# A change to a kernel

A Trainium2 kernel in Tile for eight cores. Each change is traced through the code before it is run; then its result is given, and at the end why.

## The inputs

From the reference program:

~~~python
kernel_name = 'mk_adj_preln_d1_adj_512_30dd0a'
_drawn_inputs = setup_float32
def setup_float32(seed: int = 0):
    np.random.seed(seed)
    _w = jnp.asarray
    def _rec_inputs():
        import jax
        import jax.numpy as jnp
        _gk = jax.random.key(0)
        x = -0.0002928 + 1 * jax.random.normal(jax.random.fold_in(_gk, 1), (16, 1024, 512), jnp.float32)
        _a = jax.random.bernoulli(jax.random.fold_in(_gk, 2), 0.03125, (1024, 1024))
        _af = _a.astype(jnp.float32)
        adj = _af
        return x, adj
    x, adj = _rec_inputs()
    def _L0_gnn_setup():
        import jax, jax.numpy as jnp
        import numpy as np
        B, N, D, H = (4, 2048, 512, 8)
        HD = D // H
        key = jax.random.key(0)
        ks = jax.random.split(key, 10)
        x = jax.random.normal(ks[0], (B, N, D), dtype=jnp.float32)
        adj = (jax.random.uniform(ks[1], (N, N)) < 0.1).astype(jnp.float32)
        s = 1.0 / np.sqrt(D)
        Wq = jax.random.normal(ks[2], (D, D), dtype=jnp.float32) * s
        Wk = jax.random.normal(ks[3], (D, D), dtype=jnp.float32) * s
        Wv = jax.random.normal(ks[4], (D, D), dtype=jnp.float32) * s
        Wo = jax.random.normal(ks[5], (D, D), dtype=jnp.float32) * s
        bq = jnp.zeros((D,), jnp.float32)
        bk = jnp.zeros((D,), jnp.float32)
        bv = jnp.zeros((D,), jnp.float32)
        bo = jnp.zeros((D,), jnp.float32)
        return {'x': x, 'adj': adj, 'Wq': Wq, 'bq': bq, 'Wk': Wk, 'bk': bk, 'Wv': Wv, 'bv': bv, 'Wo': Wo, 'bo': bo}
    _L0_gnn_all = _L0_gnn_setup()
    _L0_gnn_in = {k: v for k, v in _L0_gnn_all.items() if k in ('Wq', 'bq', 'Wk', 'bk', 'Wv', 'bv', 'Wo', 'bo', )}
    del _L0_gnn_all
    return {
        "x": x,
        "adj": adj,
        "L0_gnn_Wq": _L0_gnn_in["Wq"],
        "L0_gnn_bq": _L0_gnn_in["bq"],
        "L0_gnn_Wk": _L0_gnn_in["Wk"],
        "L0_gnn_bk": _L0_gnn_in["bk"],
        "L0_gnn_Wv": _L0_gnn_in["Wv"],
        "L0_gnn_bv": _L0_gnn_in["bv"],
        "L0_gnn_Wo": _L0_gnn_in["Wo"],
        "L0_gnn_bo": _L0_gnn_in["bo"],
    }
def setup_float32(seed=0):
    import zlib
    import numpy as np
    out = dict(_drawn_inputs(seed))
    spreads = {'L0_gnn_bq': (0.0, 0.8),
     'L0_gnn_bk': (0.0, 0.8),
     'L0_gnn_bv': (0.0, 0.1),
     'L0_gnn_bo': (0.0, 0.1)}
    factors = {}
    for name, (base, spread) in spreads.items():
        noise = np.random.default_rng([zlib.crc32(name.encode()), seed]).standard_normal(out[name].shape)
        drawn = base * np.exp(spread * noise) if base else spread * noise
        out[name] = jnp.asarray(drawn.astype(out[name].dtype))
    for name, factor in factors.items():
        out[name] = (out[name] * factor).astype(out[name].dtype)
    return out
def setup_inputs():
    return {k: jnp.asarray(v).astype(jnp.bfloat16) for k, v in setup_float32(0).items()}
~~~

## The kernel

This version passes the check below. Parts that the changes do not touch are left out, as marked.

~~~python
import heapq
from contextlib import ExitStack
from concourse import bass, mybir
from concourse.libnrt import PhysicalAddress, get_dma_mask_from_physical, logical_to_physical_core_id
from concourse.masks import make_identity
AF = mybir.ActivationFunctionType
ALU = mybir.AluOpType
F32 = mybir.dt.float32
BF = mybir.dt.bfloat16
ET = mybir.EngineType
P = 128
H = 8
D = 512
N = 1024
GROUP = [list(range(8))]
def input_shard_spec():
    return {}
SHIFT = 40.0
SUM_MAX = 2.0 ** -25
SUM_MIN = 1e-27
TINY = 1e-36
SHIFT_DUE = {
    ('v', 0, 0): 10.93, ('xb', 5): 64.84, ('t', 1, 1): 10.55, ('xb', 12): 30.62, ('k', 0, 3, 0): -43.45,
    ('av', 3, 3, 0): -47.14, ('bvb',): 19.21, ('pw', 6): 19.94, ('t', 3, 0): -13.06, ('av', 2, 3, 0): -41.85,
    ('v', 0, 7): -8.41, ('q', 1, 3, 0): 0.07, ('t', 1, 0): -1.9, ('av', 0, 0, 1): -22.88, ('q', 0, 3, 0): 9.99,
    ('hn', 1, 7): 12.26, ('q', 0, 1, 1): 15.78, ('k', 1, 1, 0): -12.28, ('o', 14): -1.49, ('st', 1): 22.46,
    ('xb', 3): 9.43, ('av', 1, 1, 1): 12.84, ('t', 2, 1): -29.69, ('v', 0, 3): -11.38, ('v', 1, 1): -23.68,
    ('q', 0, 3, 1): 8.45, ('xb', 4): 22.41, ('av', 0, 3, 0): 14.27, ('t', 1, 2): 8.42, ('o', 5): -58.02,
    ('t', 5, 0): -21.05, ('av', 5, 2, 0): 22.54, ('v', 1, 5): 0.76, ('xb', 6): -13.46, ('av', 2, 1, 0): -2.4,
    ('xb', 0): -38.62, ('q', 1, 1, 1): -5.84, ('xb', 1): -68.34, ('hn', 1, 2): -2.47, ('pw', 7): -48.23,
    ('t', 4, 0): -20.84, ('q', 0, 0, 1): 17.77, ('v', 0, 4): 12.63, ('q', 1, 1, 0): -39.87, ('pw', 5): -13.96,
    ('st', 7): 70.47, ('k', 1, 0, 1): -16.86, ('st', 6): 18.08, ('k', 1, 1, 1): -4.26, ('av', 1, 2, 1): 6.19,
    ('st', 3): 70.98, ('q', 0, 2, 0): -7.48, ('v', 0, 5): 0.42, ('k', 1, 0, 0): -3.39, ('t', 6, 0): 39.43,
    ('q', 1, 0, 0): -26.65, ('av', 1, 1, 0): -12.32, ('pw', 1): 46.24, ('pw', 2): -8.67, ('v', 0, 6): 1.25,
    ('av', 1, 0, 0): -12.82, ('av', 6, 2, 0): -9.63, ('o', 2): -8.13, ('v', 1, 7): -2.55, ('hn', 1, 4): -75.78,
    ('av', 4, 0, 0): -26.14, ('q', 0, 2, 1): 12.13, ('sq',): -30.56, ('v', 0, 1): -44.46, ('av', 0, 0, 0): 10.36,
    ('k', 0, 2, 1): 8.92, ('av', 2, 0, 0): -1.92, ('av', 0, 1, 1): 4.9, ('st', 2): -26.47, ('xb', 2): -21.77,
    ('t', 1, 3): 3.38, ('av', 1, 3, 1): -72.42, ('k', 0, 2, 0): 10.73, ('xb', 15): -56.38, ('k', 0, 1, 1): 17.03,
    ('q', 1, 3, 1): 10.65, ('o', 9): 33.97, ('xb', 11): -15.19, ('h', 0, 3): -19.8, ('t', 0, 3): -14.09,
    ('av', 4, 2, 0): -16.84, ('av', 1, 2, 0): 0.1, ('xb', 7): -53.54, ('o', 10): -14.98, ('av', 0, 3, 1): -62.17,
    ('t', 0, 1): 14.89, ('v', 1, 2): 12.28, ('o', 3): -45.73, ('h', 0, 2): -8.13, ('o', 0): 16.61,
    ('av', 2, 2, 0): -2.01, ('av', 3, 0, 0): 0.06, ('v', 1, 0): 6.44, ('bias',): -2.39, ('rows',): 58.66,
    ('av', 1, 0, 1): -2.8, ('xb', 9): -46.66, ('t', 4, 1): -22.76, ('xb', 10): -7.9, ('st', 4): -40.39,
    ('o', 11): 56.55, ('av', 3, 1, 0): 18.55, ('k', 1, 3, 1): 2.3, ('q', 0, 1, 0): 20.52, ('st', 5): -26.62,
    ('av', 1, 3, 0): -3.54, ('v', 1, 3): 10.39, ('hn', 1, 3): 15.76, ('av', 4, 3, 0): 30.22, ('hn', 1, 0): -15.78,
    ('o', 12): -18.01, ('cc',): 42.43, ('o', 1): 1.82, ('k', 1, 2, 0): 4.38, ('o', 15): -71.86, ('pw', 4): 26.34,
    ('t', 2, 0): 22.22, ('av', 0, 2, 0): 4.56, ('t', 3, 1): -3.09, ('k', 0, 3, 1): 5.85, ('av', 0, 2, 1): -3.16,
    ('q', 1, 2, 1): 12.5, ('o', 6): -66.97, ('k', 0, 1, 0): 17.9, ('o', 13): 18.54, ('o', 7): -10.99,
    ('xb', 8): 32.42, ('adj_ok',): -8.77, ('t', 0, 0): 20.96, ('pw', 3): -8.55, ('av', 5, 0, 0): 35.62,
    ('st', 0): -28.45, ('o', 8): 26.5, ('xb', 13): 99.29, ('k', 0, 0, 1): -24.14, ('av', 3, 2, 0): 17.84,
    ('pw', 0): 52.86, ('hn', 1, 1): 35.79, ('v', 0, 2): -33.94, ('av', 6, 0, 0): 34.57, ('hn', 1, 5): 41.15,
    ('hn', 1, 6): 65.79, ('v', 1, 4): 1.09, ('o', 4): -20.09, ('k', 1, 3, 0): -6.53, ('av', 4, 1, 0): -57.32,
    ('xb', 14): 61.69, ('v', 1, 6): 9.88, ('t', 0, 2): 17.83, ('q', 1, 0, 1): 15.86, ('k', 1, 2, 1): 0.85,
    ('q', 1, 2, 0): 5.03, ('av', 0, 1, 0): 2.83,
}
class Job:
    def __init__(self, key, due, deps, parts, evac, engines):
        self.key, self.due, self.deps, self.parts, self.evac, self.engines = key, due, deps, list(parts), evac, engines
        self.at = None
class Planner:
    LAT = 180
    AHEAD = 300
    SLACK = 8
    LOW = 500
    HOLD = 200
    RUSH = 24
    SLOTS = 3
    WSLOTS = 2
    def __init__(self, start, done, nt, s_deps, s_emit, e_emit, m_emit, pt_free, jobs, side, ptn, m_slow):
        self.done, self.nt, self.s_deps, self.s_emit, self.e_emit, self.m_emit = done, nt, s_deps, s_emit, e_emit, m_emit
        for j in jobs:
            j.due += SHIFT_DUE.get(j.key, 0)
        self.pt_free, self.jobs, self.ptn = pt_free, sorted(jobs, key=lambda j: j.due), ptn
        self.side = [(x[0], x[1] + SHIFT_DUE.get(x[5], 0)) + x[2:] for x in side]
        self.free = dict(start)
        self.m_slow = m_slow
        self.plan = []
        self.evacs = []
        self.wrel = []
        self.cur = None
        self.s_mode = False
        self.ns = self.ne = 0
        self.masks = []
        self.times = []
    def ready(self, keys, t):
        for k in keys:
            if self.done.get(k, 1e18) > t:
                return False
        return True
    def can(self, j, t):
        if j.at is None:
            at = 0
            for k in j.deps:
                x = self.done.get(k)
                if x is None:
                    return False
                at = max(at, x)
            j.at = at
        return j.at <= t
    def put(self, eng, t, dur, fn, key=None, lat=None):
        self.plan.append((t, len(self.plan), fn))
        self.free[eng] = t + dur
        heapq.heappush(self.times, t + dur)
        if key is not None:
            self.done[key] = t + dur + (self.LAT if lat is None else lat)
            heapq.heappush(self.times, self.done[key])
    def s_free(self, n, t):
        return n < self.nt and (n < self.SLOTS or self.done.get(("E", n - self.SLOTS), 1e18) <= t) \
            and self.ready(self.s_deps(n), t)
    def pe(self, t):
        n = self.ns
        late = False
        if n < self.nt - self.RUSH:
            for j in self.jobs:
                if j.due + self.SLACK >= n:
                    break
                if self.can(j, t):
# ... lines 118 to 126 left out
        elif self.s_mode and not late and n < self.nt and self.ready(self.s_deps(n), t) \
                and self.done.get(("E", n - self.SLOTS), 1e18) <= t + self.HOLD:
            return False
        if self.cur is None:
            if len(self.wrel) >= self.WSLOTS and not self.ready([self.wrel[-self.WSLOTS]], t):
                return False
            for j in self.jobs:
                if self.can(j, t):
                    self.cur = j
                    self.jobs.remove(j)
                    if j.engines:
                        self.wrel.append(j.key)
                    break
            else:
# ... lines 141 to 143 left out
        last = not j.parts
        self.put("PE", t, cost + 109 * self.s_mode, fn, ("P",) + j.key if last else None)
        self.s_mode = False
        if last:
            if j.engines:
                self.evacs.append(j)
            else:
                self.done[j.key] = t + cost
            self.cur = None
        return True
    def evac(self, eng, t):
        for j in self.evacs:
            if eng in j.engines and self.ready([("P",) + j.key], t):
                self.evacs.remove(j)
                self.put(eng, t, j.engines[eng], lambda: j.evac(eng), j.key)
                return True
        return False
    def act(self, t):
# ... lines 162 to 165 left out
        if x is not None and (x[1] <= n or n == self.ns):
            return self.take(x, t)
        if n < self.ns and self.ready([("S", n)], t) and (n < self.ptn or self.ready(self.pt_free(n - self.ptn), t)):
            self.put("ACT", t, 904, lambda: self.e_emit(n), ("E", n))
            self.masks.append(n)
# ... lines 171 to 173 left out
    def other(self, eng, t):
        return min((x for x in self.side if x[0] == eng and self.ready(x[2], t)), key=lambda x: x[1], default=None)
    def take(self, x, t):
        self.side.remove(x)
        self.put(x[0], t, x[3], x[4], x[5], x[6])
        return True
    def dve(self, t):
        if self.evac("DVE", t):
            return True
        if any("DVE" in j.engines and self.done[("P",) + j.key] < t + self.AHEAD for j in self.evacs):
            return False
        m = next((n for n in self.masks if self.ready([("E", n), ("adj", n)], t)), None)
# ... lines 186 to 193 left out
    def pool(self, t):
        x = self.other("POOL", t)
        if x is not None:
            return self.take(x, t)
        m = next((n for n in self.masks if self.m_slow(n) and self.ready([("E", n), ("adj", n)], t)), None)
        if m is not None:
            self.masks.remove(m)
            self.put("POOL", t, 2073, lambda: self.m_emit(m, "POOL"), ("M", m))
            return True
        return False
# ... lines 204 to 207 left out
        step = {"ACT": self.act, "DVE": self.dve, "POOL": self.pool, "PE": self.pe}
# ... lines 209 to 219 left out
def exact_softmax_path(tc, ins, out, bad):
    nc = tc.nc
    x, adj = ins["x"], ins["adj"]
    with tc.If(bad != 0):
        with tc.sbuf_pool(name="fc", bufs=1) as fc, tc.sbuf_pool(name="fw", bufs=2) as fw, \
                tc.psum_pool(name="fs", bufs=2) as fs, tc.psum_pool(name="fm", bufs=2) as fm:
            idn = fc.tile([P, P], BF, name="f_idn")
            make_identity(nc, idn[:])
            mhalf = fc.tile([P, 1], F32, name="f_mhalf")
            nc.gpsimd.memset(mhalf[:], -0.5)
            W = {}
            bias = {}
            for n in "qkvo":
                W[n] = fc.tile([P, 4, D], BF, name=f"f_W{n}")
                nc.sync.dma_start(out=W[n][:], in_=ins[f"L0_gnn_W{n}"][:, :].rearrange("(c p) d -> p c d", p=P))
                bias[n] = fc.tile([P, D], BF, name=f"f_b{n}")
                nc.sync.dma_start(out=bias[n][:], in_=ins[f"L0_gnn_b{n}"][:].partition_broadcast(P))
            neg = fc.tile([P, 8, N], F32, name="f_neg")
            for i in range(8):
                ab = fw.tile([P, N], BF, name="f_ab", tag="f_p")
# ... lines 240 to 242 left out
            xt = fc.tile([P, 8, D], BF, name="f_xt")
            hT = fc.tile([P, 4, N], BF, name="f_hT")
            qT = fc.tile([P, 4, N], BF, name="f_qT")
            kT = fc.tile([P, 4, N], BF, name="f_kT")
            V = fc.tile([P, 8, D], BF, name="f_V")
            def flip(dst, src, n):
                w = fm.tile([P, 1024], BF, name="f_w", tag="f_w")
                for c in range(n):
                    nc.tensor.transpose(w[:, c * P:(c + 1) * P], src[:, c * P:(c + 1) * P], idn[:])
                nc.scalar.copy(dst, w[:, 0:n * P].rearrange("p (c k) -> p c k", c=n))
            def linear(n, i):
                w = fm.tile([P, D], F32, name="f_w", tag="f_w")
                for c in range(4):
                    nc.tensor.matmul(w[:], hT[:, c, i * P:(i + 1) * P], W[n][:, c, :], start=(c == 0), stop=(c == 3))
                return w
            with tc.For_i(0, 16, 1) as bi:
                nc.sync.dma_start(out=xt[:], in_=x[bass.ds(bi, 1), :, :].rearrange("o (t p) d -> p (o t) d", p=P))
                for i in range(8):
                    st = fw.tile([P, 6], F32, name="f_st")
                    mv = fw.tile([P, 2], F32, name="f_mv")
                    hn = fw.tile([P, D], BF, name="f_hn")
                    nc.vector.bn_stats(st[:], xt[:, i, :])
                    nc.vector.bn_aggr(mv[:], st[:])
                    nc.vector.tensor_scalar(mv[:, 1:2], mv[:, 1:2], 1e-5, None, ALU.add)
                    nc.gpsimd.tensor_tensor(mv[:, 1:2], mv[:, 1:2], mhalf[:], ALU.pow)
                    nc.vector.tensor_scalar(hn[:], xt[:, i, :], mv[:, 0:1], mv[:, 1:2], ALU.subtract, ALU.mult)
                    nc.vector.tensor_scalar(hn[:], hn[:], 0.0, None, ALU.max)
                    flip(hT[:, :, i * P:(i + 1) * P], hn, 4)
                for i in range(8):
                    for n, dst in (("q", qT), ("k", kT)):
                        r = fw.tile([P, D], BF, name="f_r", tag="f_hn")
                        nc.vector.tensor_tensor(r[:], linear(n, i)[:], bias[n][:], ALU.add)
                        flip(dst[:, :, i * P:(i + 1) * P], r, 4)
                    nc.vector.tensor_tensor(V[:, i, :], linear("v", i)[:], bias["v"][:], ALU.add)
                for i in range(8):
                    at = fw.tile([P, D], BF, name="f_at")
                    for h in range(H):
                        rows, c = slice(64 * (h % 2), 64 * (h % 2) + 64), h // 2
                        s = fs.tile([P, N], F32, name="f_s")
                        for j in range(2):
                            nc.tensor.matmul(s[:, j * 512:j * 512 + 512], qT[rows, c, i * P:(i + 1) * P],
                                             kT[rows, c, j * 512:j * 512 + 512], start=True, stop=True)
                        sc = fw.tile([P, N], F32, name="f_sc")
                        nc.vector.scalar_tensor_tensor(sc[:], s[:], 0.125, neg[:, i, :], ALU.mult, ALU.add)
                        nm = fw.tile([P, 1], F32, name="f_nm")
                        nc.vector.tensor_reduce(nm[:], sc[:], mybir.AxisListType.X, ALU.max)
                        nc.vector.tensor_scalar(sc[:], sc[:], nm[:], None, ALU.subtract)
                        z = fw.tile([P, 1], F32, name="f_z")
                        p = fw.tile([P, N], BF, name="f_p", tag="f_p")
                        nc.scalar.activation(p[:], sc[:], AF.Exp, accum_out=z[:])
                        pT = fw.tile([P, 8, P], BF, name="f_pT")
                        flip(pT[:], p, 8)
                        o = fm.tile([P, 64], F32, name="f_o", tag="f_w")
# ... lines 296 to 298 left out
                        nc.vector.reciprocal(z[:], z[:])
                        nc.vector.tensor_scalar(at[:, h * 64:h * 64 + 64], o[:], z[:], None, ALU.mult)
                    aT = fw.tile([P, 4, P], BF, name="f_aT")
                    flip(aT[:], at, 4)
                    w = fm.tile([P, D], F32, name="f_w", tag="f_w")
                    for c in range(4):
                        nc.tensor.matmul(w[:], aT[:, c, :], W["o"][:, c, :], start=(c == 0), stop=(c == 3))
                    xb = fw.tile([P, D], F32, name="f_xb")
                    nc.gpsimd.tensor_tensor(xb[:], xt[:, i, :], bias["o"][:], ALU.add)
                    r = fw.tile([P, D], BF, name="f_res")
                    nc.vector.tensor_tensor(r[:], w[:], xb[:], ALU.add)
                    nc.sync.dma_start(out=out[bass.ds(bi, 1), i * P:(i + 1) * P, :].rearrange("o p d -> p (o d)"), in_=r[:])
def kernel(tc, ins, outs):
# ... lines 312 to 314 left out
    NE = 17
    ND = 12
    WARM = 80
    with ExitStack() as es0:
        flg = es0.enter_context(tc.sbuf_pool(name="flg", bufs=1))
        badi = flg.tile([1, 1], mybir.dt.int32, name="badi")
        fast_path(tc, ins, out, units, NE, ND, WARM, badi)
        bad = nc.values_load(badi[0:1, 0:1], min_val=0, max_val=P)
        exact_softmax_path(tc, ins, out, bad)
def fast_path(tc, ins, out, units, NE, ND, WARM, badi):
    nc = tc.nc
    x, adj = ins["x"], ins["adj"]
    with ExitStack() as es:
        cst = es.enter_context(tc.sbuf_pool(name="cst", bufs=1))
        big = es.enter_context(tc.sbuf_pool(name="big", bufs=1))
        ptp = es.enter_context(tc.sbuf_pool(name="ptp", bufs=10))
        drp = es.enter_context(tc.tile_pool(name="drp", bufs=1, space=bass.MemoryType.DRAM))
        wk = es.enter_context(tc.sbuf_pool(name="wk", bufs=4))
        sps = es.enter_context(tc.psum_pool(name="sps", bufs=3))
        wps = es.enter_context(tc.psum_pool(name="wps", bufs=2))
        idn = cst.tile([P, P], BF, name="idn")
        make_identity(nc, idn[:])
        tab = cst.tile([P, 1], F32, name="tab")
        nc.vector.memset(tab[:], 0.0)
        nc.scalar.activation(tab[:], tab[:], AF.Sigmoid)
        mhalf = cst.tile([P, 1], F32, name="mhalf")
        nc.gpsimd.memset(mhalf[:], -0.5)
        land = drp.tile([ND, 8, P, D], BF, name="land")
        xt = [big.tile([P, 8, D], BF, name=f"xt{b}", tag=f"xt{b}") for b in range(2)]
        hn = {}
        hT = [big.tile([P, 4, N], BF, name=f"hT{b}", tag=f"hT{b}") for b in range(2)]
        hA = big.tile([P, 4, 256], BF, name="hA")
        qT = [big.tile([P, 4, N], BF, name=f"qT{b}", tag=f"qT{b}") for b in range(2)]
        kT = [big.tile([P, 4, N], BF, name=f"kT{b}", tag=f"kT{b}") for b in range(2)]
        va = [big.tile([P, 8, H, 65], BF, name=f"va{b}") for b in range(2)]
        adjT = big.tile([P, 8, N], BF, name="adjT")
        W = {n: cst.tile([P, 4, D], BF, name=f"W{n}") for n in "qkvo"}
        bqk = cst.tile([8, P], BF, name="bqk")
        bqkT = cst.tile([P, 8], F32, name="bqkT")
        bvT = cst.tile([P, 4], BF, name="bvT")
        bvb = cst.tile([P, 4, P], BF, name="bvb")
        cvec = cst.tile([P, D], F32, name="cvec")
        bo = cst.tile([P, D], BF, name="bo")
        def wsrc(n):
            return ins[f"L0_gnn_W{n}"][:, :].rearrange("(c p) d -> p c d", p=P)
        zr = cst.tile([P, H, 16], F32, name="zr")
        ones = cst.tile([P, 1], BF, name="ones")
        ok = cst.tile([P, 2], F32, name="ok")
        okall = cst.tile([P, 8], F32, name="okall")
        land_ok = cst.tile([P, 8], F32, name="land_ok")
        nc.gpsimd.memset(ones[:], 1.0)
        nc.gpsimd.memset(okall[:], 1.0)
        nc.gpsimd.memset(land_ok[:], 1.0)
        myadj = wk.tile([P, N], BF, name="myadj", bufs=1)
        nc.scalar.dma_start(out=bqk[0:4, :], in_=ins["L0_gnn_bq"][:].rearrange("(c p) -> c p", p=P))
        nc.scalar.dma_start(out=bqk[4:8, :], in_=ins["L0_gnn_bk"][:].rearrange("(c p) -> c p", p=P))
        def load_x(b, i0, i1, step):
            for arm in tc.SwitchCoreId([ET.SP], n=256):
                xs = x[2 * (arm.logical % 8) + b, :, :]
                for i in range(i0, i1, step):
                    nc.sync.dma_start(out=xt[b][:, i:i + step, :],
                                      in_=xs[P * i:P * (i + step), :].rearrange("(t p) d -> p t d", p=P))
        with tc.manual_schedule(engines={ET.SP}):
            load_x(0, 0, 4, 2)
            nc.sync.dma_start(out=W["k"][:], in_=wsrc("k"))
            nc.sync.dma_start(out=W["q"][:], in_=wsrc("q"))
            load_x(0, 4, 8, 2)
            nc.sync.dma_start_transpose(out=adjT[:, :, 0:512], in_=adj[0:512, :])
            nc.sync.dma_start(out=W["v"][:], in_=wsrc("v"))
            nc.sync.dma_start(out=bo[:], in_=ins["L0_gnn_bo"][:].partition_broadcast(P))
            load_x(1, 0, 8, 8)
            nc.sync.dma_start_transpose(out=adjT[:, :, 512:1024], in_=adj[512:1024, :])
            nc.sync.dma_start(out=W["o"][:], in_=wsrc("o"))
            nc.sync.dma_start(out=bvT[:], in_=ins["L0_gnn_bv"][:].rearrange("(c p) -> p c", p=P))
            pid = nc.sync.partition_id()
            nc.sync.dma_start(out=myadj[:], in_=adj[bass.ds(pid * P, P), :])
        for b in range(2):
            nc.gpsimd.memset(va[b][:, :, :, 64:65], 1.0)
        rstd = {}
        PTN = 20
        def ln_stats(b, i2):
            mv = wk.tile([P, 2, 2], F32, name="mv", tag="mv")
            rs = wk.tile([P, 2, 1], F32, name="rs", tag="rs")
            st = wk.tile([P, 2, 6], F32, name="st", tag="st")
            for t in range(2):
                nc.vector.bn_stats(st[:, t, :], xt[b][:, 2 * i2 + t, :])
            for t in range(2):
                nc.vector.bn_aggr(mv[:, t, :], st[:, t, :])
            nc.vector.tensor_scalar(rs[:], mv[:, :, 1:2], 1e-5, None, ALU.add)
            nc.gpsimd.tensor_tensor(rs[:], rs[:], mhalf[:].unsqueeze(1).to_broadcast([P, 2, 1]), ALU.pow)
            rstd[b, i2] = mv, rs
        def ln_norm(b, i2):
            mv, rs = rstd[b, i2]
            for t in range(2):
                i = 2 * i2 + t
                hn[b, i] = wk.tile([P, D], BF, name="hn", tag="hn", bufs=4)
                nc.vector.tensor_scalar(hn[b, i][:], xt[b][:, i, :], mv[:, t, 0:1], rs[:, t, :],
                                        ALU.subtract, ALU.mult)
        def ln_stats1(i):
            mv = wk.tile([P, 4], F32, name="mv1", tag="mv1")
            st = wk.tile([P, 6], F32, name="st1", tag="st1")
            nc.vector.bn_stats(st[:], xt[1][:, i, :])
            nc.vector.bn_aggr(mv[:, 0:2], st[:])
            rstd[1, i] = mv
        def ln_pow1(i):
            mv = rstd[1, i]
            nc.gpsimd.tensor_scalar(mv[:, 2:3], mv[:, 1:2], 1e-5, None, ALU.add)
            nc.gpsimd.tensor_tensor(mv[:, 2:3], mv[:, 2:3], mhalf[:], ALU.pow)
            nc.gpsimd.tensor_scalar(mv[:, 3:4], mv[:, 0:1], mv[:, 2:3], -1.0, ALU.mult, ALU.mult)
        def ln_norm1(i):
            mv = rstd[1, i]
            h = wk.tile([P, D], BF, name="hn", tag="hn", bufs=4)
            nc.scalar.activation(h[:], xt[1][:, i, :], AF.Relu, scale=mv[:, 2:3], bias=mv[:, 3:4])
            nc.sync.dma_start_transpose(out=hT[1][:, :, i * P:(i + 1) * P], in_=h[:])
        def wtile(dt=F32):
            return wps.tile([P, 512 if dt == F32 else 1024], dt, name="w", tag="w")
        def hold(fn):
            v = []
            def get():
                if not v:
                    v.append(fn())
                return v[0]
            return get
        def h0(kc, i2):
            return hA[:, kc, :] if i2 == 0 else hT[0][:, kc, 256 * i2:256 * i2 + 256]
        def transpose_h(b, i2):
            w = hold(lambda: wtile(BF)[:].rearrange("p (t c k) -> p t c k", t=2, c=4))
            def pe():
                for t in range(2):
                    for c in range(4):
                        nc.tensor.transpose(w()[:, t, c, :], hn[b, 2 * i2 + t][:, c * P:(c + 1) * P], idn[:])
            def ev(eng):
                o = (hA[:] if i2 == 0 else hT[b][:, :, 256 * i2:256 * i2 + 256]).rearrange("p c (t k) -> p t c k", t=2)
                if eng == "ACT":
                    nc.scalar.activation(o, w(), AF.Relu)
                else:
                    nc.vector.tensor_scalar(o, w(), 0.0, None, ALU.max)
            return [(8 * 66, pe)], ev, {"DVE": 598, "ACT": 904}
        def four(w, lhs, rhs):
            def part(kcs):
                for kc in kcs:
                    nc.tensor.matmul(w(), lhs(kc), rhs(kc), start=(kc == 0), stop=(kc == 3))
            return [(2 * 263, lambda: part((0, 1))), (2 * 263, lambda: part((2, 3)))]
        def proj_qk(b, which, c, half):
            dst, j0 = (qT, 0) if which == "q" else (kT, 4)
            w = hold(lambda: wtile()[:])
            def ev(eng):
                o = dst[b][:, c, half * 512:half * 512 + 512]
                bias = bqkT[:, j0 + c:j0 + c + 1]
                if eng == "DVE":
                    nc.vector.tensor_scalar(o, w(), bias, None, ALU.add)
                else:
                    nc.scalar.activation(o, w(), AF.Identity, bias=bias)
            if b == 0 and half == 0:
                def part(i2):
                    for kc in range(4):
                        nc.tensor.matmul(w()[:, 256 * i2:256 * i2 + 256], W[which][:, kc, c * P:(c + 1) * P],
                                         h0(kc, i2), start=(kc == 0), stop=(kc == 3))
# ... lines 473 to 477 left out
        def proj_v(b, i):
            w = hold(lambda: wtile()[:])
            def ev(eng):
                (nc.scalar.copy if eng == "ACT" else nc.vector.tensor_copy)(
                    va[b][:, i, :, 0:64], w().rearrange("p (h e) -> p h e", h=H))
            return four(w, lambda kc: hA[:, kc, i * P:(i + 1) * P] if b == 0 and i < 2 else
                        hT[b][:, kc, i * P:(i + 1) * P], lambda kc: W["v"][:, kc, :]), ev, \
                {"ACT": 478, "DVE": 598}
        pts = {}
        def tile_of(n):
            i, t = divmod(n, 2)
            return gaps[i] + (t,)
        stiles = {}
        def s_emit(n):
            u, pr, j, t = tile_of(n)
            b, q0, qb = units[u]
            nk = 512 // qb
            s = stiles[n] = sps.tile([P, 2, nk, qb], F32, name="s", tag="s")
            kt0 = (2 * j + t) * nk
            for kk in range(nk):
                for h in range(2):
                    r = slice(64 * h, 64 * h + 64)
                    nc.tensor.matmul(s[:, h, kk, :], kT[b][r, pr, (kt0 + kk) * P:(kt0 + kk + 1) * P],
                                     qT[b][r, pr, q0:q0 + qb], start=True, stop=True)
        def e_emit(n):
            u, pr, j, t = tile_of(n)
            b, q0, qb = units[u]
            pt = pts[u, pr, 2 * j + t] = ptp.tile([P, 2, 512 // qb, qb], BF, name="pt", tag="pt", bufs=PTN)
            nc.scalar.activation(pt[:], stiles.pop(n)[:], AF.Sigmoid, scale=0.125, bias=-SHIFT)
        def m_emit(n, eng):
            u, pr, j, t = tile_of(n)
            b, q0, qb = units[u]
            nk = 512 // qb
            kt0 = (2 * j + t) * nk
            pt = pts[u, pr, 2 * j + t]
            m = adjT[:, kt0:kt0 + nk, q0:q0 + qb].unsqueeze(1).to_broadcast([P, 2, nk, qb])
            (nc.gpsimd if eng == "POOL" else nc.vector).tensor_tensor(pt[:], pt[:], m, ALU.mult)
        attn = {}
        def av(u, pr, heads):
# ... lines 517 to 522 left out
            def part(todo):
                for i, qt in todo:
                    h = heads[i]
                    for kt in range(8):
                        pt = pts[u, pr + h // 2, kt // nk]
                        nc.tensor.matmul(w()[:, i, qt, :], pt[:, h % 2, kt % nk, qt * P:(qt + 1) * P],
                                         va[b][:, kt, 2 * pr + h, :], start=(kt == 0), stop=(kt == 7))
            def ev(eng):
                if u not in attn:
                    attn[u] = wk.tile([P, nq, D], BF, name="attn", tag="attn", bufs=3)
                e0 = 8 * b + q0 // P
                rz = zr[:, h0:h0 + nh, e0:e0 + nq].unsqueeze(3)
                nc.vector.tensor_scalar(rz, w()[:, :, :, 64:65], TINY, None, ALU.max)
                nc.vector.reciprocal(rz, rz)
                nc.vector.tensor_tensor(attn[u][:, :, h0 * 64:(h0 + nh) * 64].rearrange("p q (h e) -> p h q e", h=nh),
                                        w()[:, :, :, 0:64], rz.to_broadcast([P, nh, nq, 64]), ALU.mult)
            todo = [(i, qt) for i in range(nh) for qt in range(nq)]
            return [(2 * 264, lambda x=todo[k:k + 2]: part(x)) for k in range(0, len(todo), 2)], ev, {"DVE": 755}
        def out_bias():
            w = hold(lambda: wtile()[:])
            def pe():
                for c in range(4):
                    nc.tensor.matmul(w(), bvb[:, c, :], W["o"][:, c, :], start=(c == 0), stop=(c == 3))
            return [(1052, pe)], lambda eng: nc.vector.tensor_tensor(cvec[:], w(), bo[:], ALU.add), {"DVE": 650}
        def trans_o(u, qt, n=4):
            w = hold(lambda: wtile(BF)[:, 0:512].rearrange("p (c k) -> p c k", c=4))
            def pe():
                for c in range(n):
                    nc.tensor.transpose(w()[:, c, :], attn[u][:, qt, c * P:(c + 1) * P], idn[:])
            def ev(eng):
                aT = aTs[u, qt] = wk.tile([P, 4, P], BF, name="aT", tag="aT", bufs=3)
                (nc.scalar.copy if eng == "ACT" else nc.vector.tensor_copy)(aT[:, 0:n, :], w()[:, 0:n, :])
            return [(66 * n, pe)], ev, {"DVE": 331, "ACT": 371}
# ... lines 556 to 558 left out
        def last_o(u, half):
            aT = aTs[u, 0]
            if half == 0:
                last_w.append(sps.tile([P, 1024], F32, name="s", tag="s"))
            else:
                t = sps.tile([P, 2048], BF, name="s", tag="s")
                nc.tensor.transpose(t[:, 0:P], attn[u][:, 0, 3 * P:4 * P], idn[:])
                nc.scalar.copy(aT[:, 3, :], t[:, 0:P])
            for c in range(3) if half == 0 else (3,):
                nc.tensor.matmul(last_w[0][:, 0:512], aT[:, c, :], W["o"][:, c, :], start=(c == 0), stop=(c == 3))
        def make_xb(u, qt):
            b, q0, qb = units[u]
            xbs[u, qt] = wk.tile([P, D], F32, name="xb", tag="xb", bufs=7)
            nc.gpsimd.tensor_tensor(xbs[u, qt][:], xt[b][:, q0 // P + qt, :], cvec[:], ALU.add)
        def proj_o(u, qt, e):
            w = hold(lambda: wtile()[:])
            return four(w, lambda c: aTs[u, qt][:, c, :], lambda c: W["o"][:, c, :]), \
                lambda eng: finish_o(u, qt, e, w()), {"DVE": 602}
        def finish_o(u, qt, e, w):
            b, q0, qb = units[u]
            mn = big.tile([P, D], BF, name=f"mine{e}", tag=f"mine{e % 10}")
            xb = xbs[u, qt]
            for c0, c1 in ((0, D),) if u < len(units) - 1 else ((0, D // 2), (D // 2, D)):
                nc.vector.tensor_tensor(mn[:, c0:c1], w[:, c0:c1], xb[:, c0:c1], ALU.add)
                unsent.append((b, q0 // P + qt, e, mn, c0, c1))
                e += 1
            flush()
# ... lines 586 to 589 left out
        def flush():
            while coll and unsent:
                send(coll[0], *unsent[0])
                sent.append(unsent.pop(0))
        def open_coll():
            land2.extend(big.tile([P, 8, D], BF, name=f"land2{t}", tag=f"{t}0") for t in ("xt", "hT", "qT", "kT"))
            shared = [land[:], land_ok[:]] + [t[:] for t in land2]
            coll.append(es.enter_context(tc.collective(replica_groups=GROUP, shared_outs=shared, sems=NE + 1)))
            flush()
        def send(cc, b, ti, e, mn, c0, c1):
            ob = out.rearrange("(r b) (t p) d -> b t r p d", b=2, p=P)[b, ti, :, :, c0:c1]
            for arm in tc.SwitchCoreId([ET.Pool, ET.SP], n=256):
# ... lines 602 to 605 left out
                if rank == 0:
                    if not sent:
                        cc.wait_entry_barrier(synchronizes=[land[:], land_ok[:]] + [t[:] for t in land2])
                    nc.sync.dma_start(out=ob[0], in_=mn[:, c0:c1])
                    tot = 0
# ... lines 611 to 613 left out
                    if e < ND:
                        cc.wait_inc(sem, tot, acquire=[land[e]])
                        nc.sync.dma_start(out=ob[1:8], in_=land[e, 1:8])
                    else:
                        to = land2[min(e, 15) - ND][:, 1:8, c0:c1]
                        cc.wait_inc(sem, tot, acquire=[to])
                        nc.sync.dma_start(out=ob[1:8].rearrange("r p d -> p r d"), in_=to)
                else:
# ... lines 622 to 625 left out
        def check_adj():
            sq = wk.tile([P, N], BF, name="sq", bufs=1)
            nc.gpsimd.tensor_tensor(sq[:], myadj[:], myadj[:], ALU.mult)
            return sq
        def check_rows():
            g = wk.tile([P, 16 * H], F32, name="g", bufs=1)
# ... lines 632 to 636 left out
            for arm in tc.SwitchCoreId([ET.Pool], n=256):
                rank = arm.logical % 8
                base = arm.logical - rank
                dst = logical_to_physical_core_id(base, arm.node_id_4)
                cc = coll[0]
                sem = cc.sems[NE]
                if rank == 0:
                    tot = 0
                    for r in range(1, 8):
                        src = logical_to_physical_core_id(base + r, arm.node_id_4)
                        tot += bin(get_dma_mask_from_physical(src, arm.pa.phys)).count("1")
                    cc.wait_inc(sem, tot, acquire=[land_ok[:]])
                    nc.gpsimd.tensor_copy(okall[:, 1:8], land_ok[:, 1:8])
                    nc.gpsimd.tensor_copy(okall[:, 0:1], ok[:, 0:1])
                else:
                    pa = PhysicalAddress.from_phys(dst, node_id=arm.node_id_4)
                    cc.remote_dma(land_ok[:, rank:rank + 1], ok[:, 0:1], remote_sem=sem, pid=pa.pnc, routing_id=pa.rid,
                                  dma_engine_mask=get_dma_mask_from_physical(arm.pa.phys, dst))
        def count_bad():
            mn = wk.tile([P, 1], F32, name="mnok", bufs=1)
            bd = wk.tile([P, 1], BF, name="bd", bufs=1)
            nc.vector.tensor_reduce(mn[:], okall[:], mybir.AxisListType.X, ALU.min)
            nc.vector.tensor_scalar(bd[:], mn[:], 0.5, None, ALU.is_lt)
            w = wtile()
            nc.tensor.matmul(w[0:1, 0:1], bd[:], ones[:], start=True, stop=True)
            nc.vector.tensor_copy(badi[:], w[0:1, 0:1])
# ... lines 663 to 673 left out
        for n in range(nt):
            done["adj", n] = 22050 if units[tile_of(n)[0]][1] < 512 else 30900
        jobs = []
        def job(key, due, deps, work):
            jobs.append(Job(key, due, deps, *work))
        for i2 in (2, 3):
            job(("h", 0, i2), -100, [("n", i2)], transpose_h(0, i2))
        for b in range(2):
# ... lines 682 to 692 left out
            for i in range(8):
                job(("v", b, i), first[fu, 1] + i / 2, [("h", 0, i // 2) if b == 0 else ("h", 1, i), "Wv"], proj_v(b, i))
        job(("bias",), 30, ["Wo", ("bvb",)], out_bias())
        side = []
        e = 0
        users = {}
        for u, (b, q0, qb) in enumerate(units):
            nq = qb // P
            avs = []
            for pr in range(4):
# ... lines 703 to 707 left out
                for h in ((0,), (1,)) if nq == 4 else (tuple(range(2 * (pr - p0 + 1))),):
                    key = ("av", u, p0, h[0])
                    job(key, last[u, pr] + (-5 if end and pr < 3 else 5), deps, av(u, p0, h))
                    avs.append(key)
                    for x in range(p0, pr + 1):
                        users.setdefault((u, x), []).append(key)
            if u == len(units) - 1:
                side.append(("DVE", nt, avs, 850, check_rows, ("rows",), 0))
                side.append(("POOL", 80, [("S", 4 * e), ("o", e - 7)], 1105, lambda u=u: make_xb(u, 0), ("xb", e), 180))
                job(("t", u, 0), nt - 5, avs[:-1], trans_o(u, 0, 3))
                job(("oa",), nt - 4, [("t", u, 0), ("E", nt - 1), ("xb", e)], ([(789, lambda u=u: last_o(u, 0))], None, {}))
                break
            for qt in range(nq):
                side.append(("POOL", 20 + 4 * e, [("S", 4 * e), ("bias",)] + [("o", e - 7)] * (e >= 7), 1105, lambda u=u, qt=qt: make_xb(u, qt), ("xb", e), 180))
                job(("t", u, qt), last[u, 3] + 5 + (4 if u < 2 else 2) * qt, avs + [("bias",)], trans_o(u, qt))
                job(("o", e), last[u, 3] + 5.5 + (4 if u < 2 else 2) * qt, [("t", u, qt), ("xb", e)],
                    proj_o(u, qt, e))
                e += 1
        for i in range(8):
            side.append(("DVE", 6 + 3 * i, ["x1"] + [("hn", 1, i - 4)] * (i >= 4), 805, lambda i=i: ln_stats1(i), ("st", i), 180))
            side.append(("POOL", 6 + 3 * i, [("st", i)], 1100, lambda i=i: ln_pow1(i), ("pw", i), 200))
            side.append(("ACT", 7 + 3 * i, [("pw", i)], 571, lambda i=i: ln_norm1(i), ("hn", 1, i), 0))
        sq = []
        side.append(("POOL", 20, ["bv"], 550, lambda: nc.gpsimd.tensor_copy(
            bvb[:], bvT[:].unsqueeze(2).to_broadcast([P, 4, P])), ("bvb",), 180))
        side.append(("POOL", 0, [("h", 1, 7), ("S", 63), ("xb", 7)], 5000, open_coll, ("cc",), 0))
        def adj_ok():
            nc.vector.tensor_tensor(sq[0][:], sq[0][:], myadj[:], ALU.is_equal)
            nc.vector.tensor_reduce(ok[:, 0:1], sq[0][:], mybir.AxisListType.X, ALU.min)
        side.append(("POOL", 44, ["myadj", ("hn", 1, 7)], 2073, lambda: sq.append(check_adj()), ("sq",), 180))
        side.append(("DVE", 60, [("sq",)], 1700, adj_ok, ("adj_ok",), 0))
        class Plan(Planner):
            def put(self, eng, t, dur, fn, key=None, lat=None):
                super().put(eng, t, dur, fn, key, lat)
                if key is not None and key[0] == "hn":
                    self.done["h", 1, key[2]] = t + dur + 4500
                    heapq.heappush(self.times, t + dur + 4500)
        pl = Plan({"PE": T0, "ACT": 20200, "DVE": 22460, "POOL": 22000}, done, nt,
                  lambda n: [("k", units[tile_of(n)[0]][0], tile_of(n)[1],
                              (2 * tile_of(n)[2] + tile_of(n)[3]) * (512 // units[tile_of(n)[0]][2]) // 4),
                             ("q", units[tile_of(n)[0]][0], tile_of(n)[1], units[tile_of(n)[0]][1] // 512)],
                  s_emit, e_emit, m_emit, lambda n: users[tile_of(n)[0], tile_of(n)[1]], jobs, side, PTN,
                  lambda n: 4 <= n < nt - 8 and (tile_of(n)[2] == 0 if units[tile_of(n)[0]][2] == 512 else n % 3 == 0))
        order = pl.run()
        with tc.manual_schedule(engines={ET.PE, ET.Activation, ET.DVE, ET.Pool}), ExitStack() as es:
            def warm(n):
                t = sps.tile([P, 2, 1, 512], F32, name="s", tag="s")
                for i in range(n):
                    nc.tensor.matmul(t[:, i % 2, 0, 0:P], idn[:], idn[:], start=True, stop=True)
            def now(work, eng):
                for _, fn in work[0]:
                    fn()
                work[1](eng)
            warm(56)
            w = wtile(BF)
            nc.tensor.transpose(w[:, 0:8], bqk[:], idn[0:8, 0:8])
            nc.scalar.copy(bqkT[:], w[:, 0:8])
            ln_stats(0, 0)
            ln_stats(0, 1)
            ln_norm(0, 0)
            now(transpose_h(0, 0), "ACT")
            warm(8)
            ln_norm(0, 1)
            now(transpose_h(0, 1), "DVE")
            warm(4)
            ln_stats(0, 2)
            ln_stats(0, 3)
            kq = {n: wtile() for n in "kq"}
            for half in range(2):
                for n in "kq":
                    cols = slice(256 * half, 256 * half + 256)
                    for kc in range(4):
                        nc.tensor.matmul(kq[n][:, cols], W[n][:, kc, 0:P], h0(kc, half),
                                         start=(kc == 0), stop=(kc == 3))
                    j = "qk".index(n) * 4
                    nc.scalar.activation((qT if n == "q" else kT)[0][:, 0, cols], kq[n][:, cols], AF.Identity,
                                         bias=bqkT[:, j:j + 1])
            ln_norm(0, 2)
            ln_norm(0, 3)
            for fn in order:
                fn()
            last_o(len(units) - 1, 1)
            finish_o(len(units) - 1, 0, e, last_w[0][:, 0:512])
            count_bad()
~~~

## The check

Each version is built for the chip and then run in the instruction-level simulator with its race detector on. The run must end, and the outputs must be finite and agree with the reference within bounds. A version can fail by a data race, a semaphore race, a deadlock, NaN or inf, wrong values, a read of memory that it has not written, or a refusal by the build. The simulator fills memory that was never written with NaN and refuses most reads of bytes that still belong to an earlier tile. Tile gives a tile its slot at its first write; tiles of one tag take their slots in the order in which the code first writes them, while other ready work may be reordered; a deadlock over slots is found when the kernel is built.

## Change 1, to the kernel above

~~~diff
--- before.py
+++ after.py
@@ -19,40 +19,6 @@
 SUM_MAX = 2.0 ** -25
 SUM_MIN = 1e-27
 TINY = 1e-36
-SHIFT_DUE = {
-    ('v', 0, 0): 10.93, ('xb', 5): 64.84, ('t', 1, 1): 10.55, ('xb', 12): 30.62, ('k', 0, 3, 0): -43.45,
-    ('av', 3, 3, 0): -47.14, ('bvb',): 19.21, ('pw', 6): 19.94, ('t', 3, 0): -13.06, ('av', 2, 3, 0): -41.85,
-    ('v', 0, 7): -8.41, ('q', 1, 3, 0): 0.07, ('t', 1, 0): -1.9, ('av', 0, 0, 1): -22.88, ('q', 0, 3, 0): 9.99,
-    ('hn', 1, 7): 12.26, ('q', 0, 1, 1): 15.78, ('k', 1, 1, 0): -12.28, ('o', 14): -1.49, ('st', 1): 22.46,
-    ('xb', 3): 9.43, ('av', 1, 1, 1): 12.84, ('t', 2, 1): -29.69, ('v', 0, 3): -11.38, ('v', 1, 1): -23.68,
-    ('q', 0, 3, 1): 8.45, ('xb', 4): 22.41, ('av', 0, 3, 0): 14.27, ('t', 1, 2): 8.42, ('o', 5): -58.02,
-    ('t', 5, 0): -21.05, ('av', 5, 2, 0): 22.54, ('v', 1, 5): 0.76, ('xb', 6): -13.46, ('av', 2, 1, 0): -2.4,
-    ('xb', 0): -38.62, ('q', 1, 1, 1): -5.84, ('xb', 1): -68.34, ('hn', 1, 2): -2.47, ('pw', 7): -48.23,
-    ('t', 4, 0): -20.84, ('q', 0, 0, 1): 17.77, ('v', 0, 4): 12.63, ('q', 1, 1, 0): -39.87, ('pw', 5): -13.96,
-    ('st', 7): 70.47, ('k', 1, 0, 1): -16.86, ('st', 6): 18.08, ('k', 1, 1, 1): -4.26, ('av', 1, 2, 1): 6.19,
-    ('st', 3): 70.98, ('q', 0, 2, 0): -7.48, ('v', 0, 5): 0.42, ('k', 1, 0, 0): -3.39, ('t', 6, 0): 39.43,
-    ('q', 1, 0, 0): -26.65, ('av', 1, 1, 0): -12.32, ('pw', 1): 46.24, ('pw', 2): -8.67, ('v', 0, 6): 1.25,
-    ('av', 1, 0, 0): -12.82, ('av', 6, 2, 0): -9.63, ('o', 2): -8.13, ('v', 1, 7): -2.55, ('hn', 1, 4): -75.78,
-    ('av', 4, 0, 0): -26.14, ('q', 0, 2, 1): 12.13, ('sq',): -30.56, ('v', 0, 1): -44.46, ('av', 0, 0, 0): 10.36,
-    ('k', 0, 2, 1): 8.92, ('av', 2, 0, 0): -1.92, ('av', 0, 1, 1): 4.9, ('st', 2): -26.47, ('xb', 2): -21.77,
-    ('t', 1, 3): 3.38, ('av', 1, 3, 1): -72.42, ('k', 0, 2, 0): 10.73, ('xb', 15): -56.38, ('k', 0, 1, 1): 17.03,
-    ('q', 1, 3, 1): 10.65, ('o', 9): 33.97, ('xb', 11): -15.19, ('h', 0, 3): -19.8, ('t', 0, 3): -14.09,
-    ('av', 4, 2, 0): -16.84, ('av', 1, 2, 0): 0.1, ('xb', 7): -53.54, ('o', 10): -14.98, ('av', 0, 3, 1): -62.17,
-    ('t', 0, 1): 14.89, ('v', 1, 2): 12.28, ('o', 3): -45.73, ('h', 0, 2): -8.13, ('o', 0): 16.61,
-    ('av', 2, 2, 0): -2.01, ('av', 3, 0, 0): 0.06, ('v', 1, 0): 6.44, ('bias',): -2.39, ('rows',): 58.66,
-    ('av', 1, 0, 1): -2.8, ('xb', 9): -46.66, ('t', 4, 1): -22.76, ('xb', 10): -7.9, ('st', 4): -40.39,
-    ('o', 11): 56.55, ('av', 3, 1, 0): 18.55, ('k', 1, 3, 1): 2.3, ('q', 0, 1, 0): 20.52, ('st', 5): -26.62,
-    ('av', 1, 3, 0): -3.54, ('v', 1, 3): 10.39, ('hn', 1, 3): 15.76, ('av', 4, 3, 0): 30.22, ('hn', 1, 0): -15.78,
-    ('o', 12): -18.01, ('cc',): 42.43, ('o', 1): 1.82, ('k', 1, 2, 0): 4.38, ('o', 15): -71.86, ('pw', 4): 26.34,
-    ('t', 2, 0): 22.22, ('av', 0, 2, 0): 4.56, ('t', 3, 1): -3.09, ('k', 0, 3, 1): 5.85, ('av', 0, 2, 1): -3.16,
-    ('q', 1, 2, 1): 12.5, ('o', 6): -66.97, ('k', 0, 1, 0): 17.9, ('o', 13): 18.54, ('o', 7): -10.99,
-    ('xb', 8): 32.42, ('adj_ok',): -8.77, ('t', 0, 0): 20.96, ('pw', 3): -8.55, ('av', 5, 0, 0): 35.62,
-    ('st', 0): -28.45, ('o', 8): 26.5, ('xb', 13): 99.29, ('k', 0, 0, 1): -24.14, ('av', 3, 2, 0): 17.84,
-    ('pw', 0): 52.86, ('hn', 1, 1): 35.79, ('v', 0, 2): -33.94, ('av', 6, 0, 0): 34.57, ('hn', 1, 5): 41.15,
-    ('hn', 1, 6): 65.79, ('v', 1, 4): 1.09, ('o', 4): -20.09, ('k', 1, 3, 0): -6.53, ('av', 4, 1, 0): -57.32,
-    ('xb', 14): 61.69, ('v', 1, 6): 9.88, ('t', 0, 2): 17.83, ('q', 1, 0, 1): 15.86, ('k', 1, 2, 1): 0.85,
-    ('q', 1, 2, 0): 5.03, ('av', 0, 1, 0): 2.83,
-}
 class Job:
     def __init__(self, key, due, deps, parts, evac, engines):
         self.key, self.due, self.deps, self.parts, self.evac, self.engines = key, due, deps, list(parts), evac, engines
@@ -68,10 +34,7 @@
     WSLOTS = 2
     def __init__(self, start, done, nt, s_deps, s_emit, e_emit, m_emit, pt_free, jobs, side, ptn, m_slow):
         self.done, self.nt, self.s_deps, self.s_emit, self.e_emit, self.m_emit = done, nt, s_deps, s_emit, e_emit, m_emit
-        for j in jobs:
-            j.due += SHIFT_DUE.get(j.key, 0)
-        self.pt_free, self.jobs, self.ptn = pt_free, sorted(jobs, key=lambda j: j.due), ptn
-        self.side = [(x[0], x[1] + SHIFT_DUE.get(x[5], 0)) + x[2:] for x in side]
+        self.pt_free, self.jobs, self.side, self.ptn = pt_free, sorted(jobs, key=lambda j: j.due), list(side), ptn
         self.free = dict(start)
         self.m_slow = m_slow
         self.plan = []
@@ -410,6 +373,28 @@
                 hn[b, i] = wk.tile([P, D], BF, name="hn", tag="hn", bufs=4)
                 nc.vector.tensor_scalar(hn[b, i][:], xt[b][:, i, :], mv[:, t, 0:1], rs[:, t, :],
                                         ALU.subtract, ALU.mult)
+        two = {}
+        def ln_mixed(step):
+            x3 = xt[0][:, 3, :]
+            if step == 0:
+                for n in ("st", "mv", "sm", "rs"):
+                    two[n] = wk.tile([P, {"st": 6, "mv": 2, "sm": 2, "rs": 2}[n]], F32, name=f"two_{n}", bufs=1)
+                two["junk"] = wk.tile([P, D], BF, name="hn", tag="hn", bufs=4)
+                nc.scalar.activation(two["junk"][:], x3, AF.Identity, accum_out=two["sm"][:, 0:1])
+                nc.vector.bn_stats(two["st"][:], xt[0][:, 2, :])
+                nc.gpsimd.tensor_scalar(two["sm"][:, 0:1], two["sm"][:, 0:1], -1.0 / D, None, ALU.mult)
+                nc.scalar.activation(two["junk"][:], x3, AF.Square, bias=two["sm"][:, 0:1], accum_out=two["sm"][:, 1:2])
+                nc.vector.bn_aggr(two["mv"][:], two["st"][:])
+                nc.vector.tensor_scalar(two["rs"][:, 0:1], two["mv"][:, 1:2], 1e-5, None, ALU.add)
+            elif step == 1:
+                nc.gpsimd.tensor_scalar(two["rs"][:, 1:2], two["sm"][:, 1:2], 1.0 / D, 1e-5, ALU.mult, ALU.add)
+                nc.gpsimd.tensor_tensor(two["rs"][:], two["rs"][:], mhalf[:].to_broadcast([P, 2]), ALU.pow)
+            else:
+                for i in (2, 3):
+                    hn[0, i] = wk.tile([P, D], BF, name="hn", tag="hn", bufs=4)
+                nc.vector.tensor_scalar(hn[0, 2][:], xt[0][:, 2, :], two["mv"][:, 0:1], two["rs"][:, 0:1],
+                                        ALU.subtract, ALU.mult)
+                nc.vector.tensor_scalar(hn[0, 3][:], x3, two["sm"][:, 0:1], two["rs"][:, 1:2], ALU.add, ALU.mult)
         def ln_stats1(i):
             mv = wk.tile([P, 4], F32, name="mv1", tag="mv1")
             st = wk.tile([P, 6], F32, name="st1", tag="st1")
@@ -763,11 +748,12 @@
             nc.tensor.transpose(w[:, 0:8], bqk[:], idn[0:8, 0:8])
             nc.scalar.copy(bqkT[:], w[:, 0:8])
             ln_stats(0, 0)
-            ln_stats(0, 1)
+            ln_mixed(0)
             ln_norm(0, 0)
+            ln_mixed(1)
             now(transpose_h(0, 0), "ACT")
             warm(8)
-            ln_norm(0, 1)
+            ln_mixed(2)
             now(transpose_h(0, 1), "DVE")
             warm(4)
             ln_stats(0, 2)
~~~

### Trace

1. The diff, in order.
 - `SHIFT_DUE` is deleted: a table of offsets to planner due values; no memory of its own.
 - `Planner.__init__`: the two uses of `SHIFT_DUE` go; `self.side` becomes `list(side)`, jobs are sorted on raw `due`.
 - `ln_mixed(step)` is added: tiles `two_st`, `two_mv`, `two_sm`, `two_rs` (pool `wk`, `bufs=1`), a `junk` tile under tag `hn` (4 slots), and `hn[0,2]`, `hn[0,3]` under tag `hn`.
 - The prologue: `ln_stats(0, 1)` becomes `ln_mixed(0)`, `ln_mixed(1)` is inserted after `ln_norm(0, 0)`, `ln_norm(0, 1)` becomes `ln_mixed(2)`.

2. Names. Does anything still read `SHIFT_DUE`? The printed uses were the two in `__init__`, both gone. Does anything read `rstd[0, 1]`, which `ln_stats(0, 1)` wrote? Only `ln_norm(0, 1)` would, and it is removed. `transpose_h(0, 1)` reads `hn[b, 2 * i2 + t]` = `hn[0,2]`, `hn[0,3]`, both assigned at step 2 before the call. All names resolve.

3. Arithmetic of row tile 2: `bn_stats`, `bn_aggr` into `two_mv` give mean in column 0 and variance in column 1; `rs[:,0] = var + 1e-5`; pow -0.5; `(x - mean) * rs`. Equal to `ln_norm`.

4. Row tile 3. `sm[:,0]` = sum of x by `accum_out`; GpSimd multiplies by -1/512, so `sm[:,0]` = -mean. `Square` with `bias=sm[:,0]` gives (x - mean)^2, and its accumulator goes to `sm[:,1]`. `rs[:,1] = sm[:,1]/512 + 1e-5`, then pow over both columns. The last line is `(x3 + sm0) * rs1` = (x - mean) * rstd. The population variance matches that of `bn_aggr`. The accumulator adds fp32 results, as the Trainium skill's page on ScalarE activation tables says, so the bf16 output `junk` does not round the sums.

5. Does the accumulator start fresh? `exact_softmax_path` uses `accum_out=z[:]` on a fresh tile as a row sum, in the same way. For that path too the destination is unwritten beforehand, as is `sm[:,0:1]` here. The operation writes the sum; the reading that it adds to old bytes would also need the tile initialised, and the fallback code, which the kernel builds, does not do so. That fallback may not execute on these inputs, so it is evidence of the interface rather than of a run.

6. Operand legality. `nc.gpsimd.tensor_scalar` on `[P,1]` F32 in SBUF with immediates: `ln_pow1` has the same form. `tensor_tensor(two["rs"], two["rs"], mhalf.to_broadcast([P,2]), ALU.pow)`: `mhalf` is `[P,1]`, broadcast along the free dimension; `ln_stats` used `[P,2,1]`. Both inputs are SBUF, and GpSimd touches no PSUM. `Identity` with no bias and `Square` with an AP bias of F32 `[P,1]` are legal forms. `hn` adds take two F32 `[P,1]` pointer scalars, sharing a dtype as the page on DVE scalar operands requires.

7. Does `Square` or `Identity` disturb the table set? `Sigmoid` is loaded first; the skill says cheap functions fill every set and lists `square` among budget-1 functions. A switch would cost time only.

8. Dependencies across engines in `ln_mixed(0)`. ACT writes `sm0`; GpSimd reads and rewrites it; ACT reads it as bias and writes `sm1`. DVE writes `rs0` at step 0. Step 1 on GpSimd writes `rs1` from `sm1`, then pow over both columns reads `rs0` (DVE) and `rs1` (GpSimd). Step 2 on DVE reads `rs`, `sm0`, `mv`. Each pair is a tile access under one tile name, so Tile tracks RAW and WAR and emits the semaphore, `manual_schedule` fixing order rather than removing dependencies. `junk` is written twice by ACT: a WAW on one engine, and its values are never read. The page on GPSIMD warns about cores reading partitions another core wrote; here every instruction reads its own partition's column.

9. Order on each queue as written. ACT: `copy(bqkT)`, Identity, Square, then the `transpose_h(0,0)` evacuation. GpSimd: `ln_stats(0,0)` pow, `sm0` scale, `rs1`, pow. DVE: `bn_stats(0..1)`, `bn_stats(2)`, aggr, `rs0`, `ln_norm(0,0)`, later step 2. Is there a cycle? ACT Square waits on GpSimd's scale, which waits on ACT Identity, earlier on ACT. GpSimd's `rs1` waits on Square. DVE's step 2 waits on GpSimd. The scale sits behind the pow of `ln_stats(0,0)`, which of the other engines waits only on DVE. Nothing waits backwards.

10. Slots of tag `hn`, 4 slots. First writes in code order: `junk`, `hn[0,0]`, `hn[0,1]`, `hn[0,2]`, `hn[0,3]`, then `hn[0,4]`... Previously `hn[0,0]`, `[0,1]`, `[0,2]`, `[0,3]` filled the slots. Now the fifth, `hn[0,3]`, can take the slot of `junk`, whose last access is `Square`; the value it needs, `rs1`, already waits on `Square`. `hn[0,2]` takes the fourth slot.
 Then `hn[0,4]`, `hn[0,5]` (`ln_norm(0,2)`) can take slots of `hn[0,0]`, `hn[0,1]`, released by the transposes of `transpose_h(0,0)`, issued earlier. `hn[0,6]`, `hn[0,7]` can take those of `hn[0,2]`, `hn[0,3]`, released by `transpose_h(0,1)`, also earlier.
 Is the ACT-issued `junk` first written before `hn[0,0]`? `ln_mixed(0)` precedes `ln_norm(0,0)` in the code. No deadlock.

11. The `mv`, `rs`, `st` tags have 4 slots; now 3 `ln_stats` calls use them, fewer than before. Growth is 12 floats per partition plus padding for four tiles. SBUF pads to 32×128B, i.e. about 32 bytes per partition each, roughly 128 bytes in all; small, so no sum.

12. Does x arrive in time? `load_x(0, 0, 4, 2)` loads tiles 0-1 then 2-3; x3 reads are tracked on `xt[0]`.

13. Planner without shifts. Does the order now break? The plan is a simulated list schedule: jobs run only when `can` holds, side entries only when `ready`. Dues affect only the order and time at which ready work is taken. One hazard is a job whose slots block: `xb` has `bufs=7` and side entries carry `("o", e - 7)`; `attn` has `bufs=3`, `aT` `bufs=3`, `mine{e % 10}` ten, all in code order. `aT` slots: `t` jobs and `o` jobs; with raw dues `t` at `last+5+4*qt`, `o` at `last+5.5+4*qt`, so each `o` follows its `t` closely, whereas the shifted table scattered them. `attn[u+3]` first written needs `trans_o(u, *)` before; raw `av` due grows with u and the `t` jobs follow within about 17 of `last[u,3]`.

14. `hn` slots within the plan: `ln_norm1(i)` takes a slot, with `st` at `i >= 4` gated on `("hn",1,i-4)`. `hn[0,6]`'s transposes are jobs `("h",0,3)`, due -100 raw, so early on PE. `hn(1,i)` can take slots of `hn[0,4..7]`, freed by these early PE jobs. `mv1`/`st1` have 4 slots with the same gate.
 `("cc",)` raw due 80 gated on `("h",1,7)`, `("S",63)`, `("xb",7)`; `land2` reuses tags `xt0`, `hT0`, `qT0`, `kT0`. Does any batch-0 reader come after `open_coll` in the plan? `xb 7` is the last batch-0 `xt` read if batch 0 has tiles 0-7 in units before 63, and the gate holds it whatever the dues. `v` of batch 0 reads `hT0`, `first[fu,1]+i/2` dues far earlier. `check_rows` and `run` are partly left out; the raw order is the base these dues were written for.

15. Weighing. The new statistics are exact, each cross-engine read is tracked, and slots release forward. The riskiest new access is `hn[0,3]` taking `junk`'s slot, closed by `Square` preceding `rs[:,1:2]`. The leftover doubt is a slot cycle in the unshifted plan. The forecast is a pass.

Verdict before the run: it passes the check (chance of passing: 85 in 100).

### Result

The version was refused by the build.

~~~text
ValueError: Not enough space for pool "wk" with 38.4375 kb per partition, max_allocated=0 in MemoryType.SB. There was 38.3125 kb per partition left
Pool allocated at kernel.py:336
~~~

## Trying a fix

The build stops at pool "wk": it needs 38.4375 kb per partition and 38.3125 kb are left, an overrun of 0.125 kb, or 128 bytes. Step 11 counted exactly this growth but never compared it with the free space. The overrun comes from `name=f"two_{n}", bufs=1` in `ln_mixed`: no tag is given, so `two_st`, `two_mv`, `two_sm` and `two_rs` each open a tag of their own, padded to 32 bytes. The printed `wk` tiles without them already come to 39232 bytes, or 38.3125 kb, an exact fit. `junk` and `hn` reuse tag `hn` and add nothing. A repair must give back all 128 bytes. The tags `st`, `mv` and `rs` have four slots each and lost one user with `ln_stats(0, 1)`, so their slots can hold the new tiles without shrinking any buffer.

~~~diff
--- before.py
+++ after.py
@@ -379,5 +379,6 @@
             if step == 0:
                 for n in ("st", "mv", "sm", "rs"):
-                    two[n] = wk.tile([P, {"st": 6, "mv": 2, "sm": 2, "rs": 2}[n]], F32, name=f"two_{n}", bufs=1)
+                    two[n] = wk.tile([P, {"st": 6, "mv": 2, "sm": 2, "rs": 2}[n]], F32, name=f"two_{n}",
+                                     tag={"st": "st", "mv": "mv", "sm": "mv", "rs": "rs"}[n])
                 two["junk"] = wk.tile([P, D], BF, name="hn", tag="hn", bufs=4)
                 nc.scalar.activation(two["junk"][:], x3, AF.Identity, accum_out=two["sm"][:, 0:1])
~~~

Each new tile fits its tag's slot, so `wk` returns to 38.3125 kb, exactly what is left. Tags `st` and `rs` get four tiles for four slots. Tag `mv` gets five: the last, in `ln_stats(0, 3)`, can take the slot of `ln_stats(0, 0)`, whose last reader `ln_norm(0, 0)` is earlier on DVE, so no cycle arises. The remaining risk is a slot cycle in the unshifted plan, which the refusal hid; it weighs less than the exact space account. Chance of passing: 85 in 100.

The patched version passed the check.

The run confirms that the four statistics tiles can live in the slots of `st`, `mv` and `rs`, and that the unshifted plan it exposed builds and passes; the patched version was not run on a chip. The patch cures the fault: the space needed really falls, and nothing of the change is given up. The total of 39,232 bytes takes four query tiles per `attn`, since `units` is left out; the message's figure bears that out.

## Why change 1 failed

The deciding rule comes from the message: a pool's whole size must fit in what earlier pools leave. Calling `ln_stats` fewer times frees nothing by itself, because a tag keeps all its `bufs` slots. Before the change the pool fitted with no byte to spare. The idle slots become useful once the new tiles carry those tags.

On a chip. The build refuses this version, so no program exists and nothing reaches a chip.

The trace in hindsight. Step 11 visited the place and got the number right, "roughly 128 bytes in all", then closed it with "small, so no sum". It assumed spare room without looking for any. The printed `flg`, `cst`, `big` and `ptp` tiles give 173,600 bytes; with `wk` before the change the total is 212,832, within 160 bytes of 208 KiB (212,992), a figure the Trainium skill's page on SBUF itself calls approximate. With the growth added, only 32 bytes would remain on paper, so the message's capacity, 160 bytes lower, decides. That nearness should have reopened the question.

The same step's remark that three `ln_stats` calls use the tags, "fewer than before", is true but lowers no space total: four slots stay reserved. It pointed at the room that the patched version uses.

Step 7 leans on `square` having a small error budget to place it in every table set; the skill lists relu, copy, identity and abs as examples of such filler. Step 14 gives `("cc",)` a raw due of 80, but its entry, which begins `side.append(("POOL", 0, [("h", 1, 7), ("S", 63), ("xb", 7)]`, has 0; the 80 belongs to the last unit's `make_xb`. The slip does not matter, since the three keys in that list hold `open_coll` back at either due. Step 13 gives `4*qt` as the spacing of the `t` and `o` dues; the code has that for `u < 2` only and `2 * qt` for the later units, but each `o` still lies half a due after its `t`. The doubt of step 13 about the unshifted plan is cleared by the patched version, which also lacks `SHIFT_DUE` and passes.

To carry over. When a change adds even a few tiny tiles to a pool in a kernel whose printed tiles nearly fill SBUF, add up the pools in padded bytes, counting every tag at its full `bufs` however often it is used. Growth is small only against the room left.
